# A change to a kernel

A Trainium2 kernel in raw Bass. Each change is traced through the code before it is run; then its result is given, and at the end why.

## The inputs

The reference program's inputs, by name, type and shape:

~~~text
x: float32 [8, 112, 256]
ctx_1024: float32 [8, 375, 256]
mask_Bx1xSxS2_ik1: int32 [8, 1, 112, 375]
L0_attn_Wa_w: float32 [256, 256]
L0_attn_Wa_b: float32 [256]
L0_attn_Wb_w: float32 [256, 256]
L0_attn_Wb_b: float32 [256]
L0_attn_Wo_w: float32 [256, 256]
L0_attn_Wo_b: float32 [256]
L0_attn_C_w: float32 [256, 256]
L0_attn_C_b: float32 [256]
L0_attn_ln_g: float32 [256]
L0_attn_ln_b: float32 [256]
L0_attn_f1_w: float32 [1024, 256]
L0_attn_f1_b: float32 [1024]
L0_attn_f2_w: float32 [256, 1024]
L0_attn_f2_b: float32 [256]
L0_attn_p_w: float32 [256, 256]
L0_attn_p_b: float32 [256]
L0_attn_head_weights: float32 [16]
L0_xattn_Wq: float32 [256, 256]
L0_xattn_bq: float32 [256]
L0_xattn_Wk: float32 [256, 256]
L0_xattn_bk: float32 [256]
L0_xattn_Wv: float32 [256, 256]
L0_xattn_bv: float32 [256]
L0_ffn_w_router: float32 [256, 8]
L0_ffn_w_gating: float32 [256, 8]
L0_ffn_w_gate: float32 [8, 256, 1024]
L0_ffn_w_up: float32 [8, 256, 1024]
L0_ffn_w_down: float32 [8, 1024, 256]
~~~

## The kernel

This version passes the check below. Parts that the changes do not touch are left out, as marked.

~~~python
import concourse.bass as bass
from concourse import mybir
from contextlib import ExitStack
F32 = mybir.dt.float32
F32R = mybir.dt.float32r
I32 = mybir.dt.int32
ALU = mybir.AluOpType
ACT = mybir.ActivationFunctionType
AX = mybir.AxisListType
B, S, D = 8, 112, 256
SK = 375
H, DH = 16, 16
P = 128
KB = D // P
T = B * S
HALF = T // 2
BH = B // 2
FF = 1024
NF = FF // P
E = 8
KT, NK = 125, 3
HH = H // KB
HG = 4
NG = H // HG
GP = HG * DH
MR = S + HH
VW = DH + 1
RING = 4
LEAD = RING - 1
LN_EPS = 1e-5
MASKED = -1e30
W_A, W_B, W_O, W_C, W_P, W_Q, W_K, W_V = range(8)
# ... lines 33 to 43 stand in the diff
    with ctx:
        def sb(name, shape, dt=F32, to=ctx):
            return to.enter_context(nc.sbuf_tensor(name, shape, dt))
        def sem(name):
            return ctx.enter_context(nc.semaphore(name))
        xs = sb("xs", [S, B, D])
        consts = sb("consts", [P, P + HG + HH])
        cols = sb("cols", [P, 18])
        rowv = sb("rowv", [KT, 7, D])
        wsq = sb("wsq", [P, 8, KB, D])
        wrt = sb("wrt", [P, KB, 2 * E])
        stats = sb("stats", [S, 4, B, 6])
        mv = sb("mv", [S, 4, B, 2])
        var = sb("var", [S, 4, B])
        rstd = sb("rstd", [S, 4, B])
        nhalf = sb("nhalf", [S, B])
        raw = sb("raw", [P, 2, 12 * D])
# ... lines 61 to 63 left out
        w2hi = sb("w2hi", [P, 2, NF // 2 * D], F32R, to=ffw)
        ffw.close()
        whi = sb("whi", [P, RING, 6 * P], F32R)
        wlo = sb("wlo", [P, RING, 6 * P], F32R)
        qhl = sb("qhl", [P, 2, KB, T], F32R)
        qhi, qlo = qhl[:, 0, :, :], qhl[:, 1, :, :]
        ident = consts[:, 0:P]
        headmask = consts[:, P:P + HG]
        rowmask = consts[:, P + HG:P + HG + HH]
        cw_dram = nc.dram_tensor("cw_dram", (E, T), F32, kind="Internal").ap()
        bank = ctx.enter_context(nc.psum_tensor("bank", [P, 8, 512], F32))
        one = ctx.enter_context(ExitStack())
        zt = sb("zt", [S, B, D], to=one)
        xn = sb("xn", [S, B, D], to=one)
        nT = sb("nT", [P, KB, T], to=one)
        aT = sb("aT", [P, KB, T], to=one)
        bT = sb("bT", [P, KB, T], to=one)
        hT = sb("hT", [P, KB, T], to=one)
        uT, qf = aT, bT
        uhi, ulo = qhi, qlo
        zb = sb("zb", [S, BH, D], to=one)
        bsum = sb("bsum", [S, D], to=one)
        fT = sb("fT", [P, 2, HALF], to=one)
        fhi = sb("fhi", [P, 2, HALF], F32R, to=one)
        flo = sb("flo", [P, 2, HALF], F32R, to=one)
        w2lo = sb("w2lo", [P, 2, NF // 2 * D], F32R, to=one)
        one.close()
        two = ctx.enter_context(ExitStack())
        weighed = sb("weighed", [MR, KB, HH, S], F32R, to=two)
        prob = sb("prob", [KT, KB, NK, HH * S], to=two)
        qb = [[], []]
        for part in ("high", "low"):
            qb[1].append(sb(f"qb1_{part}", [P, NG, HG, S], F32R, to=two))
        osum = sb("osum", [S, H], to=two)
        orec = sb("orec", [S, H], to=two)
        att = sb("att", [S, H, DH], to=two)
        smaxT = sb("smaxT", [MR, KB, S], to=two)
# ... lines 101 to 106 stand in the diff
        cxt = sb("cxt", [P, 2, KB, SK], to=two)
        keys = sb("keys", [P, 2, NG, SK + 1], F32R, to=two)
        qboth = sb("qboth", [P, 2, NG, S], to=two)
        vs = sb("vs", [KT, 2, NK, H, VW], to=two)
        mask_in = sb("mask_in", [S, 2, SK], I32, to=two)
# ... lines 112 to 134 stand in the diff
        in_ff = [sem(f"in_ff{n}") for n in range(2)]
        in_ctx = [sem(f"in_ctx{n}") for n in range(2)]
        in_mask = [sem(f"in_mask{n}") for n in range(2)]
        in_w = [sem(f"in_w{n}") for n in range(2)]
        out_cw, in_cw, out_done = sem("out_cw"), sem("in_cw"), sem("out_done")
        var_ready, rstd_ready, norm_ready = sem("var_ready"), sem("rstd_ready"), sem("norm_ready")
        dve_step = sem("dve_step")
        pool_step = sem("pool_step")
        turned, turned_out = sem("turned"), sem("turned_out")
# ... lines 144 to 153 left out
        qboth_ready, qb_ready, s_done, max_ready = (
            sem("qboth_ready"), sem("qb_ready"), sem("s_done"), sem("max_ready"))
        maxT_done, maxT_out, weighed_ready = sem("maxT_done"), sem("maxT_out"), sem("weighed_ready")
        st_done, exp_done, pv_done, o_out, o_step = (
            sem("st_done"), sem("exp_done"), sem("pv_done"), sem("o_out"), sem("o_step"))
        att_consts = sem("att_consts")
        passed = sem("passed")
        x3_float, x3_split, lg_done, soft_exp, lg_ready, cw_ready, cwT_done, cwT_ready = map(
            sem, ("x3_float", "x3_split", "lg_done", "soft_exp", "lg_ready", "cw_ready", "cwT_done", "cwT_ready"))
        w_hi, w_lo, g_done, u_done, silu_ready, h_float, hhi_ready, h_split = map(
            sem, ("w_hi", "w_lo", "g_done", "u_done", "silu_ready", "h_float", "hhi_ready", "h_split"))
# ... lines 165 to 171 left out
        def at(eng, s, count):
            eng.wait_ge(s, count + started(s))
# ... lines 174 to 180 left out
        def half(b):
            return slice(b * HALF, (b + 1) * HALF)
        def seq(b):
            return slice(b * S, (b + 1) * S)
        def pair(n):
            return bank[:, n:n + 2, 0:HALF]
# ... lines 187 to 197 left out
        def chunk(w, r, what):
            part = w[:, r, what * 2 * P:(what + 1) * 2 * P]
# ... lines 200 to 202 left out
        def _(sp):
            xv = x.rearrange("s (n b) d -> n s b d", n=2)
            sp.dma_start(xs[:, 0:BH, :], xv[0]).then_inc(in_x[0], 16)
            sp.dma_start(consts[:, :], constants).then_inc(in_consts, 16)
            sp.dma_start(cols[:, :], columns).then_inc(in_consts, 16)
            sp.dma_start(xs[:, BH:B, :], xv[1]).then_inc(in_x[1], 16)
            sp.dma_start(wsq[:, W_A:W_B + 1, :, :], square[:, W_A:W_B + 1, :, :]).then_inc(in_ab, 16)
            sp.dma_start(wsq[:, W_O:W_C + 1, :, :], square[:, W_O:W_C + 1, :, :]).then_inc(in_oc, 16)
            sp.dma_start(rowv[:, :, :], rows.rearrange("r d -> (r d)").partition_broadcast(KT)
                         .rearrange("s (r d) -> s r d", r=7)).then_inc(in_rows, 16)
            sp.dma_start(raw[:, 0, 0:KB * FF], ff1.rearrange("p k f -> p (k f)")).then_inc(in_ff[0], 16)
            sp.dma_start(raw[:, 1, 0:NF * D], ff2.rearrange("p n d -> p (n d)")).then_inc(in_ff[1], 16)
            sp.dma_start(wsq[:, W_K:W_V + 1, :, :], square[:, W_K:W_V + 1, :, :]).then_inc(in_kv, 16)
            def load_experts(e, s):
                f = slice(s * FF // 2, (s + 1) * FF // 2)
                n = slice(s * NF // 2, (s + 1) * NF // 2)
                sp.dma_start(raw_part(s, 0), gate_v[e, :, :, f]).then_inc(in_w[s], 16)
                sp.dma_start(raw_part(s, 1), up_v[e, :, :, f]).then_inc(in_w[s], 16)
                sp.dma_start(raw_part(s, 2), down_v[e, :, n, :]).then_inc(in_w[s], 16)
            def load_batch(b, s):
                sp.dma_start(cxt[:, s, :, :], context[b]).then_inc(in_ctx[s], 16)
                sp.dma_start(mask_in[:, s, :], mask[b]).then_inc(in_mask[s], 16)
            load_batch(0, 0)
            sp.dma_start(wsq[:, W_P:W_Q + 1, :, :], square[:, W_P:W_Q + 1, :, :]).then_inc(in_pq, 16)
            load_batch(1, 1)
            sp.dma_start(wrt[:, :, :], router).then_inc(in_router, 16)
            sp.wait_ge(ffw_hi, 4)
            sp.wait_ge(ffw_lo, 4)
            load_experts(0, 0)
            load_experts(0, 1)
            with sp.Fori(0, 3) as i:
# ... lines 234 to 239 stand in the diff
                    load_experts(e, s)
            ov = out.rearrange("b s d -> s b d")
            for n in range(4):
                sp.wait_ge(fin_out, n + 1)
                sp.dma_start(ov[:, 2 * n:2 * n + 2, :], xs[:, 2 * n:2 * n + 2, :]).then_inc(out_done, 16)
            sp.wait_ge(out_done, 64)
        @block.gpsimd
        def _(pool):
            count = [0]
            def link(ins):
                count[0] += 1
                ins.then_inc(pool_step, 1)
# ... lines 252 to 260 stand in the diff
            def weight_low(n, c):
                hi, lo = ((w1hi, w1lo), (w2hi, w2lo))[n]
                pool.wait_ge(ffw_hi, 2 * n + c + 1)
                pool.tensor_tensor(lo[:, c, :], raw[:, n, c * FF:(c + 1) * FF], hi[:, c, :].bitcast(F32),
                                   ALU.subtract).then_inc(ffw_lo, 1)
            def add_ln_b(h):
# ... lines 267 to 269 left out
                pool.tensor_tensor(zb[:, :, :], zt[:, h * BH:(h + 1) * BH, :],
                                   rowv[0:S, R_B, :].unsqueeze(1).to_broadcast([S, BH, D]), ALU.add)\
# ... lines 272 to 280 left out
            rsqrt(1, 0)
            weight_low(1, 1)
            add_ln_b(1)
            rsqrt(1, 1)
            for f in range(2 * NF):
                hidden_low(f)
                if f == NF + 4:
                    rsqrt(2, 0)
            def spread(b, s, k):
                pool.wait_ge(qboth_ready, b + 1)
                for part, dst in enumerate(qb[s]):
                    for g in (2 * k, 2 * k + 1):
                        q = qboth[:, part, g, :].unsqueeze(1).to_broadcast([P, HG, S])
                        m = headmask.unsqueeze(2).to_broadcast([P, HG, S])
                        pool.tensor_tensor(dst[:, g, :, :], q, m, ALU.mult).then_inc(qb_ready, 1)
            def weigh_rows(b, k, first=False):
                at(pool, maxT_out, 2 * b + k + 1)
                if not first:
                    at(pool, st_done, 6 * (b - 1) + 3 * (k + 1))
                for i in range(2):
                    heads = slice(i * HG, (i + 1) * HG)
                    v = smaxT[:, k, :].unsqueeze(1).to_broadcast([MR, HG, S])
                    m = rowmask[0:MR, heads].unsqueeze(2).to_broadcast([MR, HG, S])
                    pool.tensor_tensor(weighed[:, k, heads, :], v, m, ALU.mult).then_inc(weighed_ready, 1)
            spread(0, 0, 0)
            rsqrt(2, 1)
            spread(0, 0, 1)
            weigh_rows(0, 0, True)
            def attend(b, s):
                at(pool, st_done, 6 * (b - 1) + 3)
                spread(b + 1, 1 - s, 0)
                weigh_rows(b, 1)
# ... lines 313 to 340 stand in the diff
                split_low(1, n)
            def expert(e, more):
                accumulate(e - 1)
                for n in range(LEAD, NF):
                    split_low(e, n)
                if more:
                    for n in range(LEAD):
                        split_low(e + 1, n)
            with pool.Fori(1, E - 1) as e:
                expert(e, True)
            expert(E - 1, False)
            accumulate(E - 1)
        @block.scalar
        def _(act):
# ... lines 355 to 361 stand in the diff
            for h in range(2):
                for m in range(KB):
                    act.wait_ge(ab_done, 4 * h + m + 1)
                    act.activation(aT[:, m, half(h)], bank[:, 2 + m, 0:HALF], ACT.Tanh,
                                   bias=cols[:, C_A + m:C_A + m + 1]).then_inc(a_ready, 1)
            for n, hi in enumerate((w1hi, w2hi)):
                act.wait_ge(in_ff[n], 16)
                for c in range(2):
                    act.activation(hi[:, c, :], raw[:, n, c * FF:(c + 1) * FF], ACT.Copy).then_inc(ffw_hi, 1)
            def key_high(b, s, k, kbank=7):
                act.wait_ge(kv_done, 5 * b + k + 1)
                for i in range(2):
                    own = slice(i * GP, (i + 1) * GP)
                    ins = act.activation(keys[own, s, 2 * k + i, 0:SK], bank[own, kbank, 0:SK], ACT.Identity,
                                         bias=cols[own, C_K + k:C_K + k + 1])
                ins.then_inc(khi_ready, 1)
            key_high(0, 0, 0)
            act.wait_ge(h_ready, 4)
            turn_out(2, uT[:, :, half(0)])
            key_high(0, 0, 1, 6)
            def hidden_high(f):
                n = f % NF
# ... lines 384 to 391 left out
                act.activation(fhi[:, f % 2, :], fT[:, f % 2, :], ACT.Copy).then_inc(fhi_ready, 1)
            for f in range(2 * NF):
# ... lines 394 to 396 left out
                if f == NF + 6:
                    turn_out(4, nT[:, :, half(0)])
            def both(b):
                act.wait_ge(qb_ready, 8 * b)
                first_both(b)
            def first_both(b):
                for rows in (slice(0, GP), slice(GP, P)):
                    for i in range(2):
                        own = slice(i * GP, (i + 1) * GP)
                        ins = act.activation(qboth[rows, :, i:NG:2, :],
                                             qhl[own, :, :, bass.ds(b * S, S)].bitcast(F32), ACT.Copy)
                ins.then_inc(qboth_ready, 1)
            def max_out(b, k):
                at(act, maxT_done, 2 * b + k + 1)
                at(act, weighed_ready, 2 * (2 * b + k) - 2)
                act.activation(smaxT[:, k, :], bank[0:MR, 7, 0:S], ACT.Copy)\
                   .then_inc(maxT_out, 1)
            def exps(b, u):
                k, t = u // NK, u % NK
                at(act, st_done, 6 * b + u + 1)
                at(act, pv_done, 2 * b + k - 1)
                act.activation(prob[:, k, t, :].rearrange("p (g t) -> p g t", g=2),
                               bank[0:KT, 2 + 2 * (u % 2):4 + 2 * (u % 2), 0:HG * S], ACT.Exp).then_inc(exp_done, 1)
            act.wait_ge(q_ready, 1)
            first_both(0)
# ... lines 422 to 448 stand in the diff
                    act.wait_ge(in_w[n // 4], 48 * (e + 1))
                at(act, chunk_used, c + 1 - RING)
# ... lines 451 to 485 stand in the diff
        def _(dve):
            count = [0]
            def did(ins):
                count[0] += 1
                ins.then_inc(dve_step, 1)
# ... lines 491 to 498 stand in the diff
                for b in bs:
                    did(dve.bn_aggr(mv[:, ln, b, :], stats[:, ln, b, :]))
# ... lines 501 to 509 stand in the diff
            for h in range(2):
                dve.wait_ge(in_x[h], 16)
                statistics(0, h, xs)
                normalize(0, h, xs, xn)
                dve.sem_inc(norm_ready, 1)
            dve.wait_ge(in_rows, 16)
            did(dve.tensor_tensor(bsum[:, :], rowv[0:S, R_C, :], rowv[0:S, R_O, :], ALU.add))
            did(dve.tensor_tensor(xs[:, :, :], xs[:, :, :],
                                  rowv[0:S, R_P, :].unsqueeze(1).to_broadcast([S, B, D]), ALU.add))
            dve.wait_ge(in_consts, 32)
            dve.memset(vs[:, :, :, :, DH:VW], 1.0).then_inc(att_consts, 1)
            dve.memset(keys[:, :, :, SK:SK + 1].bitcast(F32), 0.0).then_inc(att_consts, 1)
            for h in range(2):
                for m in range(KB):
                    dve.wait_ge(ab_done, 4 * h + 2 + m + 1)
                    dve.tensor_scalar(bT[:, m, half(h)], bank[:, 4 + m, 0:HALF], cols[:, C_B + m:C_B + m + 1], None,
                                      ALU.add).then_inc(b_ready, 1)
                for m in range(KB):
                    dve.wait_ge(a_ready, 2 * h + m + 1)
                    first = aT[:, m, half(h)].rearrange("p (b t) -> p b t", b=BH)[:, :, 0:1]
                    did(dve.memset(first, 0.0))
                    sync()
                    dve.wait_ge(b_ready, 2 * h + m + 1)
                    dve.tensor_tensor_scan(hT[:, m, half(h)], aT[:, m, half(h)], bT[:, m, half(h)], 0.0,
                                           ALU.mult, ALU.add).then_inc(h_ready, 1)
            def key_low(b, s, k, kbank=7):
                dve.wait_ge(khi_ready, KB * b + k + 1)
                for i in range(2):
                    own, other = slice(i * GP, (i + 1) * GP), slice((1 - i) * GP, (2 - i) * GP)
                    ins = dve.scalar_tensor_tensor(
                        keys[other, s, 2 * k + i, 0:SK], bank[own, kbank, 0:SK], cols[own, C_K + k:C_K + k + 1],
                        keys[own, s, 2 * k + i, 0:SK].bitcast(F32), ALU.add, ALU.subtract)
                ins.then_inc(kv_out, 1)
            def values(b, s, t):
                dve.wait_ge(kv_done, 5 * b + KB + t + 1)
                dve.tensor_tensor(vs[:, s, t, :, 0:DH], bank[0:KT, 7, 0:D].rearrange("t (h d) -> t h d", h=H),
                                  rowv[:, R_V, :].rearrange("t (h d) -> t h d", h=H), ALU.add).then_inc(kv_out, 1)
            def z_of(h):
# ... lines 548 to 553 left out
                bs = slice(h * BH, (h + 1) * BH)
# ... lines 555 to 570 left out
            def split_u(h):
                dve.wait_ge(turned_out, 2 + h + 1)
# ... lines 573 to 576 left out
            def v_of(h):
                dve.wait_ge(f2_done, NF * (h + 1))
# ... lines 579 to 582 left out
            def x1_of(h):
# ... lines 584 to 591 left out
                dve.sem_inc(norm_ready, 1)
# ... lines 593 to 617 left out
            def mask_bias(b, s, loads, first=False):
                dve.wait_ge(in_mask[s], loads)
                if not first:
                    at(dve, st_done, 6 * (b - 1))
                dve.tensor_scalar(mbias[0:S, s, 0:SK], mask_in[:, s, :], 0.0, MASKED, ALU.is_equal, ALU.mult)\
                   .then_inc(mb_ready, 1)
                dve.wait_ge(mb_ready, b + 1)
                dve.tensor_reduce(some[:, s, :], mbias[0:S, s, 0:SK].bitcast(F32), AX.X, ALU.max).then_inc(mb_some, 1)
                dve.wait_ge(mb_some, 2 * b + 1)
                dve.tensor_scalar(some[:, s, :], some[:, s, :], -1.0, None, ALU.is_ge).then_inc(mb_some, 1)
            def row_max(b, s, h):
                at_all(dve, (s_done, H * b + h + 2), (max_ready, H * b + h),
                       *([(maxT_done, 2 * (b - 1) + h // HH + 1)] if h % HH == 0 else []))
                for i in range(2):
                    dve.tensor_tensor_reduce(out=scored[:, i, :], in0=bank[0:S, i, 0:SK],
                                             in1=mbias[0:S, s, 0:SK].bitcast(F32), scale=1.0, scalar=3 * MASKED,
                                             op0=ALU.add, op1=ALU.max,
                                             accum_out=smax[:, h // HH, S + h % HH + i:S + h % HH + i + 1])\
                       .then_inc(max_ready, 1)
            def output(b, s):
                at(dve, pv_done, 2 * b + 2)
                o = bank[0:S, 6, 0:H * VW].rearrange("s (h v) -> s h v", h=H)
                dve.reciprocal(orec[:, :], o[:, :, DH]).then_inc(o_step, 1)
                dve.wait_ge(o_step, 3 * b + 1)
                dve.tensor_scalar(osum[:, :], orec[:, :], some[:, s, :], None, ALU.mult).then_inc(o_step, 1)
                dve.wait_ge(o_step, 3 * b + 2)
                dve.tensor_tensor(att[:, :, :], o[:, :, 0:DH], osum[:, :].unsqueeze(2).to_broadcast([S, H, DH]),
                                  ALU.mult).then_inc(o_step, 1)
                dve.wait_ge(o_step, 3 * b + 3)
                xb = xs[:, bass.ds(b, 1), :].rearrange("s o d -> s (o d)")
                dve.tensor_tensor(xb, xb, att[:, :, :].rearrange("s h d -> s (h d)"), ALU.add).then_inc(o_out, 1)
            v_of(1)
            dve.tensor_copy(smax[:, :, 0:S], ident[0:S, 0:S].unsqueeze(1).to_broadcast([S, KB, S]))\
               .then_inc(att_consts, 1)
            dve.memset(mbias[96:MR, :, :].bitcast(F32), -1.0).then_inc(att_consts, 1)
            dve.wait_ge(att_consts, 4)
            mask_bias(0, 0, 16, True)
            x1_of(1)
            for n, h in enumerate(range(0, HH, 2)):
                row_max(0, 0, h)
# ... lines 658 to 698 stand in the diff
            sync()
            dve.tensor_tensor(lg[:, :, :, :].rearrange("s b j e -> s (b j) e"), logits.rearrange("s b j e -> s (b j) e"),
                              lmax[:, :, :].rearrange("s b j -> s (b j)").unsqueeze(2).to_broadcast([S, 2 * B, E]),
                              ALU.subtract).then_inc(lg_ready, 1)
            dve.wait_ge(soft_exp, 2)
# ... lines 704 to 707 left out
            did(dve.tensor_tensor(lg[:, :, :, :].rearrange("s b j e -> s (b j) e"),
                                  lg[:, :, :, :].rearrange("s b j e -> s (b j) e"),
                                  lsum[:, :, :].rearrange("s b j -> s (b j)").unsqueeze(2).to_broadcast([S, 2 * B, E]),
                                  ALU.mult))
            sync()
            did(dve.tensor_tensor(cw[:, :, :], lg[:, :, 0, :], lg[:, :, 1, :], ALU.mult))
            sync()
            did(dve.tensor_reduce(cws[:, :], cw[:, :, :], AX.X, ALU.add))
# ... lines 716 to 720 left out
            dve.tensor_tensor(cw[:, :, :], cw[:, :, :], cws[:, :].unsqueeze(2).to_broadcast([S, B, E]),
                              ALU.mult).then_inc(cw_ready, 1)
            def hidden(e, n):
                f = 8 * e + n
                at(dve, silu_ready, f + 1)
                dve.wait_ge(u_done, f + 1)
                at(dve, h_split, f)
                dve.tensor_tensor(hid[:, :].rearrange("p (h t) -> p h t", h=2), pair(2),
                                  sg[:, n % 2, :].rearrange("p (h t) -> p h t", h=2), ALU.mult).then_inc(h_float, 1)
                at(dve, h_float, f + 1)
                at(dve, chunk_used, f - 1)
                dve.tensor_copy(hhi[:, n % 2, :], hid[:, :]).then_inc(hhi_ready, 1)
                dve.wait_ge(hhi_ready, f + 1)
                dve.tensor_tensor(hlo[:, n % 2, :], hid[:, :], hhi[:, n % 2, :].bitcast(F32),
                                  ALU.subtract).then_inc(h_split, 1)
            def weigh(e, first=False):
                at(dve, chunk_used, 8 * e + 8)
                for m in range(KB):
                    if not first:
                        at(dve, acc_done, KB * (e - 1) + m + 1)
                    dve.tensor_tensor(yw[:, m, :].rearrange("p (h t) -> p h t", h=2), pair(4 + 2 * m),
                                      cwb[:, bass.ds(e, 1), :].rearrange("p o (h t) -> p (o h) t", h=2),
                                      ALU.mult).then_inc(y_out, 1)
            for n in range(NF):
                hidden(0, n)
            dve.wait_ge(in_cw, 16)
            weigh(0, True)
            with dve.Fori(1, E) as e:
                for n in range(NF):
                    hidden(e, n)
                weigh(e)
            for n in range(4):
                dve.wait_ge(fin_done, n + 1)
                dve.tensor_tensor(xs[:, 2 * n:2 * n + 2, :], bank[0:S, n, :].rearrange("s (b d) -> s b d", b=2),
                                  xs[:, 2 * n:2 * n + 2, :], ALU.add).then_inc(fin_out, 1)
        @block.tensor
# ... lines 757 to 768 stand in the diff
                turn(h, xn, h)
            pe.wait_ge(in_ab, 16)
            for h in range(2):
                pe.wait_ge(turned_out, h + 1)
                for j, w in enumerate((W_A, W_B)):
                    for m in range(KB):
                        if h:
                            pe.wait_ge((a_ready, b_ready)[j], m + 1)
                        for k in range(KB):
                            ins = mm(bank[:, 2 + 2 * j + m, 0:HALF], wsq[:, w, k, m * P:(m + 1) * P],
                                     nT[:, k, half(h)], start=k == 0, stop=k == KB - 1)
                        ins.then_inc(ab_done, 1)
            pe.wait_ge(in_oc, 16)
            for h in range(2):
                pe.wait_ge(h_ready, 2 * h + 2)
                pe.wait_ge(turned_out, 2)
                for b in range(BH):
                    o = bank[0:S, ZB[h] + b // 2, (b % 2) * D:(b % 2 + 1) * D]
                    for n, (src, w) in enumerate(((nT, W_O), (hT, W_C))):
                        for k in range(KB):
                            ins = mm(o, src[:, k, seq(h * BH + b)], wsq[:, w, k, :],
# ... lines 790 to 792 left out
            def three_passes(outs, pairs):
                for o, ps in zip(outs, pairs):
                    n = 3 * len(ps)
                    i = 0
                    for whi_, wlo_, mhi, mlo in ps:
                        for w, m in ((whi_, mhi), (whi_, mlo), (wlo_, mhi)):
                            last = mm(o, w, m, start=i == 0, stop=i == n - 1)
                            i += 1
                return last
# ... lines 802 to 826 left out
            def turn_x1(h):
                pe.wait_ge(norm_ready, 2 + h + 1)
                turn(4 + h, xn, h)
            def query(h, m):
                pe.wait_ge(turned_out, 4 + h + 1)
# ... lines 832 to 835 left out
            def key_value(b, s, g, loads=None, turned_before=True, kbank=7):
                if loads is not None:
                    pe.wait_ge(in_ctx[s], loads)
# ... lines 839 to 933 left out
            def attend(b, s, before, more, loads):
                def pair(h):
                    score(b, s, h)
                    score(b, s, h + 1)
# ... lines 938 to 951 left out
                pair(8)
# ... lines 953 to 956 left out
                pair(10)
# ... lines 958 to 960 left out
                pair(12)
                scores_t(b, s, 2, 0)
                former(4)
                pair(14)
                former(5)
                former(6)
                former(7)
                turn_max(b, 1, not more)
                scores_t(b, s, 2, 1)
                next_group(1)
# ... lines 971 to 976 stand in the diff
                next_pair(2)
                scores_t(b, s, 4, 0)
                now(2)
                scores_t(b, s, 4, 1)
                next_pair(4)
# ... lines 982 to 990 left out
                if more:
                    turn_max(b + 1, 0)
                scores_t(b, s, 5, 1)
            attend(0, 0, False, True, 16)
            with pe.Fori(0, 3) as i:
                for s in (1, 0):
# ... lines 997 to 1053 stand in the diff
                for m in range(KB):
                    at(pe, acc_done, KB * (E - 1) + m + 1)
                    for b in range(2):
                        ins = pe.transpose(bank[0:S, n, b * D + m * P:b * D + (m + 1) * P],
                                           acc[:, m, seq(2 * n + b)], ident)
                ins.then_inc(fin_done, 1)
def kernel(**inputs):
# ... lines 1061 to 1069 left out
    square = np.stack([in_blocks(w.T) for w in (
        block1("Wa_w"), block1("Wb_w"), block1("Wo_w"), block1("C_w"), block1("p_w"),
        get("L0_xattn_Wq"), get("L0_xattn_Wk"), get("L0_xattn_Wv"))], axis=1)
    columns = np.concatenate([v.reshape(-1, P).T for v in (
# ... lines 1074 to 1100 left out
~~~

## The check

Each version is built for the chip and then run in the instruction-level simulator with its race detector on. The run must end, and the outputs must be finite and agree with the reference within bounds. A version can fail by a data race, a semaphore race, a deadlock, NaN or inf, wrong values, a read of memory that it has not written, or a refusal by the build. The simulator fills memory that was never written with NaN and refuses most reads of bytes that still belong to an earlier tile. The race detector takes semaphore waits and drains, with what follows from them, as order. Queue order serves between TensorE's matmuls and transposes, except in the row-tile case below; on another engine it does not order a compute instruction's write after an earlier compute instruction's read, whatever the distance. It also counts as data races, when nothing orders them, two engines on one PSUM bank and 32-partition quadrant, reads included; two matmuls from different row tiles of one tiling mode into one bank and quadrant; and two Pool instructions in which different Q7 cores both read or both write the same 16 partitions, the cores being counted from each operand's start partition. A wait on an engine's compute instruction covers its earlier compute instructions. Most reads of SBUF or PSUM bytes last written under another tensor's name are refused, padding included.

## Change 1, to the kernel above

~~~diff
--- before.py
+++ after.py
@@ -33,11 +33,14 @@
 C_A, C_B, C_Q, C_K, C_F1, C_F2 = 0, 2, 4, 6, 8, 16
 R_C, R_O, R_HEAD, R_G, R_B, R_P, R_V = range(7)
 GATE_SCALE = 10.0 / (1.0 + 1.4901161193847656e-08)
-TB = (0, 6, 4, 2, 6, 4, 0, 2)
+TB = ((0, 1), (6, 7), (4, 5), (2, 3), (6, 7), (4, 5), (0, 1), (7, 1))
 ZB, FB, PB, QB = (0, 2), (4, 2), (4, 2), (4, 2)
 BESIDE = (2 * B * D + 4 * KB * T + BH * D + D + 6 * HALF + NF * D
           - (KB * HH * S + KB * NK * HH * S + 2 * NG * HG * S + 2 * H + H * DH
-             + 2 * (SK + 1) + KB * MR + 2 * SK + KB * S))
+             + 2 * (SK + 1) + KB * MR + 2 * SK + KB * S + B * D + KB * T))
+UNDER_X3 = (2 * B * D + 4 * KB * T + BH * D + D + 6 * HALF + NF * D - BESIDE
+            - (E * T + 5 * T + B * 2 * E + 4 * B + B * E + B + T))
+LN3_PARTS = (slice(0, BH), slice(BH, B - 1), slice(B - 1, B))
 LAG = 2
 def decoder_layer(nc, x, context, mask, square, ff1, ff2, columns, rows, router, gate, up, down, constants, out):
     ctx = ExitStack()
@@ -101,6 +104,8 @@
         mbias = sb("mbias", [MR, 2, SK + 1], F32R, to=two)
         smax = sb("smax", [S, KB, MR], to=two)
         scored = sb("scored", [S, 2, SK], to=two)
+        x3 = sb("x3", [S, B, D], to=two)
+        x3T = sb("x3T", [P, KB, T], to=two)
         sb("beside", [P, BESIDE], to=two)
         for part in ("high", "low"):
             qb[0].append(sb(f"qb0_{part}", [P, NG, HG, S], F32R, to=two))
@@ -112,23 +117,22 @@
         some = sb("some", [S, 2, 1], to=two)
         two.close()
         three = ctx.enter_context(ExitStack())
-        x3 = sb("x3", [S, B, D], to=three)
-        x3T = sb("x3T", [P, KB, T], to=three)
-        x3hi = sb("x3hi", [P, KB, T], F32R, to=three)
-        x3lo = sb("x3lo", [P, KB, T], F32R, to=three)
+        x3hi, x3lo = qhi, qlo
+        cwb = sb("cwb", [P, E, T], to=three)
+        sg = sb("sg", [P, 2, T], to=three)
+        hid = sb("hid", [P, T], to=three)
+        hhi = sb("hhi", [P, 2, T], F32R, to=three)
         lg = sb("lg", [S, B, 2, E], to=three)
         lmax = sb("lmax", [S, B, 2], to=three)
         lsum = sb("lsum", [S, B, 2], to=three)
         cw = sb("cw", [S, B, E], to=three)
         cws = sb("cws", [S, B], to=three)
         cwT = sb("cwT", [E, T], to=three)
-        cwb = sb("cwb", [P, E, T], to=three)
-        sg = sb("sg", [P, 2, T], to=three)
-        hid = sb("hid", [P, T], to=three)
-        hhi = sb("hhi", [P, 2, T], F32R, to=three)
+        sb("under_x3", [P, UNDER_X3], to=three)
         hlo = sb("hlo", [P, 2, T], F32R, to=three)
         yw = sb("yw", [P, KB, T], to=three)
         acc = sb("acc", [P, KB, T], to=three)
+        three.close()
         in_x = [sem(f"in_x{n}") for n in range(2)]
         in_consts, in_rows, in_ab, in_oc, in_pq, in_kv, in_router = map(
             sem, ("in_consts", "in_rows", "in_ab", "in_oc", "in_pq", "in_kv", "in_router"))
@@ -234,6 +238,11 @@
                 for s in range(2):
                     at_all(sp, (kv_done, 5 * (2 * i + s) + 5), (mb_ready, 2 * i + s + 1))
                     load_batch(2 * i + 2 + s, s)
+            sp.wait_ge(cwT_ready, 1)
+            sp.dma_start(cw_dram, cwT[:, :]).then_inc(out_cw, 16)
+            sp.wait_ge(out_cw, 16)
+            sp.dma_start(cwb[:, :, :].rearrange("p e t -> p (e t)"),
+                         cw_dram.rearrange("e t -> (e t)").partition_broadcast(P)).then_inc(in_cw, 16)
             with sp.Fori(1, E) as e:
                 for s in range(2):
                     at_all(sp, (w_hi, 8 * (e - 1) + 4 * s + 4), (w_lo, 8 * (e - 1) + 4 * s + 4))
@@ -252,9 +261,9 @@
                 pool.wait_ge(pool_step, count[0])
             begin(pool, weighed_ready, acc_done)
             link(pool.memset(nhalf[:, :], -0.5))
-            def rsqrt(ln, h):
-                pool.wait_ge(var_ready, 2 * ln + h + 1)
-                bs = slice(h * BH, (h + 1) * BH)
+            def rsqrt(ln, part, bs=None):
+                pool.wait_ge(var_ready, 2 * ln + part + 1)
+                bs = bs or slice(part * BH, (part + 1) * BH)
                 pool.tensor_tensor(rstd[:, ln, bs], var[:, ln, bs], nhalf[:, bs], ALU.pow).then_inc(rstd_ready, 1)
             rsqrt(0, 0)
             rsqrt(0, 1)
@@ -313,28 +322,29 @@
                 at(pool, st_done, 6 * b)
                 spread(b + 1, 1 - s, 1)
                 weigh_rows(b + 1, 0)
-            with pool.Fori(0, 3) as i:
-                for s in range(2):
-                    attend(2 * i + s, s)
-            attend(6, 0)
-            weigh_rows(7, 1)
             def split_low(e, n):
                 at(pool, w_hi, 8 * e + n + 1)
                 for what in range(3):
                     ins = pool.tensor_tensor(chunk(wlo, n % RING, what), raw_chunk(n // 4, n % 4, what),
                                              chunk(whi, n % RING, what).bitcast(F32), ALU.subtract)
                 ins.then_inc(w_lo, 1)
+            with pool.Fori(0, 3) as i:
+                for s in range(2):
+                    attend(2 * i + s, s)
+            attend(6, 0)
+            rsqrt(3, 0)
+            weigh_rows(B - 1, 1)
+            rsqrt(3, 1, LN3_PARTS[1])
+            for n in range(LEAD):
+                split_low(0, n)
+            rsqrt(3, 2, LN3_PARTS[2])
             def accumulate(e):
                 for m in range(KB):
                     at(pool, y_out, KB * e + m + 1)
                     at(pool, acc_done, KB * e + m)
                     pool.tensor_tensor(acc[:, m, :], acc[:, m, :], yw[:, m, :], ALU.add).then_inc(acc_done, 1)
-            for n in range(LEAD):
-                split_low(0, n)
             at(pool, o_out, B)
             link(pool.memset(acc[:, :, :], 0.0))
-            rsqrt(3, 0)
-            rsqrt(3, 1)
             for n in range(LEAD, NF):
                 split_low(0, n)
             for n in range(LEAD):
@@ -355,7 +365,12 @@
             begin(act, exp_done, maxT_out, silu_ready)
             def turn_out(n, dst):
                 act.wait_ge(turned, n + 1)
-                act.activation(dst, pair(TB[n]), ACT.Copy).then_inc(turned_out, 1)
+                if TB[n][1] == TB[n][0] + 1:
+                    ins = act.activation(dst, pair(TB[n][0]), ACT.Copy)
+                else:
+                    for k in range(KB):
+                        ins = act.activation(dst[:, k, :], bank[:, TB[n][k], 0:HALF], ACT.Copy)
+                ins.then_inc(turned_out, 1)
             turn_out(0, nT[:, :, half(0)])
             turn_out(1, nT[:, :, half(1)])
             act.wait_ge(in_consts, 32)
@@ -422,27 +437,6 @@
             turn_out(5, nT[:, :, half(1)])
             max_out(0, 0)
             act.wait_ge(q_ready, 2)
-            def attend(b, s, more):
-                if more:
-                    key_high(b + 1, 1 - s, 0)
-                exps(b, 0)
-                if more:
-                    both(b + 1)
-                exps(b, 1)
-                max_out(b, 1)
-                exps(b, 2)
-                if more:
-                    key_high(b + 1, 1 - s, 1)
-                exps(b, 3)
-                exps(b, 4)
-                if more:
-                    max_out(b + 1, 0)
-                exps(b, 5)
-            with act.Fori(0, 3) as i:
-                for s in range(2):
-                    attend(2 * i + s, s, True)
-            attend(6, 0, True)
-            attend(7, 1, False)
             def split_high(e, n):
                 c = 8 * e + n
                 if n % 4 == 0:
@@ -451,35 +445,59 @@
                 for what in range(3):
                     ins = act.activation(chunk(whi, n % RING, what), raw_chunk(n // 4, n % 4, what), ACT.Copy)
                 ins.then_inc(w_hi, 1)
-            for n in range(LEAD):
-                split_high(0, n)
-            turn_out(6, x3T[:, :, half(0)])
+            def attend(b, s, more):
+                if more:
+                    key_high(b + 1, 1 - s, 0)
+                exps(b, 0)
+                if more:
+                    both(b + 1)
+                exps(b, 1)
+                if not more:
+                    split_high(0, 0)
+                max_out(b, 1)
+                exps(b, 2)
+                if more:
+                    key_high(b + 1, 1 - s, 1)
+                exps(b, 3)
+                if not more:
+                    split_high(0, 1)
+                    turn_out(6, x3T[:, :, half(0)])
+                exps(b, 4)
+                if more:
+                    max_out(b + 1, 0)
+                else:
+                    split_high(0, 2)
+                exps(b, 5)
+            with act.Fori(0, 3) as i:
+                for s in range(2):
+                    attend(2 * i + s, s, True)
+            attend(6, 0, True)
+            attend(7, 1, False)
             turn_out(7, x3T[:, :, half(1)])
             act.wait_ge(lg_ready, 1)
             for j, scale in enumerate((1.0, GATE_SCALE)):
                 act.activation(lg[:, :, j, :], lg[:, :, j, :], ACT.Exp, scale=scale).then_inc(soft_exp, 1)
-            act.wait_ge(cwT_done, 1)
-            act.activation(cwT[:, :].rearrange("e (h t) -> e h t", h=2), bank[0:E, 5:7, 0:HALF], ACT.Copy)\
-               .then_inc(cwT_ready, 1)
-            act.wait_ge(cwT_ready, 1)
-            act.dma_start(cw_dram, cwT[:, :]).then_inc(out_cw, 16)
-            act.wait_ge(out_cw, 16)
-            act.dma_start(cwb[:, :, :].rearrange("p e t -> p (e t)"),
-                          cw_dram.rearrange("e t -> (e t)").partition_broadcast(P)).then_inc(in_cw, 16)
             def silu(e, n):
                 f = 8 * e + n
                 act.wait_ge(g_done, f + 1)
                 at(act, h_float, f - 1)
                 act.activation(sg[:, n % 2, :].rearrange("p (h t) -> p h t", h=2), pair(0), ACT.Silu)\
                    .then_inc(silu_ready, 1)
-            def expert(e, more):
+            def weights_out():
+                act.wait_ge(cwT_done, 1)
+                act.activation(cwT[:, :].rearrange("e (h t) -> e h t", h=2), bank[0:E, 6:8, 0:HALF], ACT.Copy)\
+               .then_inc(cwT_ready, 1)
+            def expert(e, more, first=False):
                 for n in range(NF):
                     silu(e, n)
+                    if first and n == 1:
+                        weights_out()
                     if n < NF - LEAD:
                         split_high(e, n + LEAD)
                     elif more:
                         split_high(e + 1, n + LEAD - NF)
-            with act.Fori(0, E - 1) as e:
+            expert(0, True, True)
+            with act.Fori(1, E - 1) as e:
                 expert(e, True)
             expert(E - 1, False)
         @block.vector
@@ -491,8 +509,10 @@
             def sync():
                 dve.wait_ge(dve_step, count[0])
             begin(dve, kv_out, max_ready, o_out, h_float, h_split, y_out)
-            def statistics(ln, h, src):
-                bs = range(h * BH, (h + 1) * BH)
+            def sequences(h, bs):
+                return range(bs.start, bs.stop) if bs else range(h * BH, (h + 1) * BH)
+            def statistics(ln, h, src, bs=None):
+                bs = sequences(h, bs)
                 for b in bs:
                     did(dve.bn_stats(stats[:, ln, b, :], src[:, b, :]))
                 sync()
@@ -501,9 +521,9 @@
                 sync()
                 dve.tensor_scalar(var[:, ln, bs.start:bs.stop], mv[:, ln, bs.start:bs.stop, 1], LN_EPS, None,
                                   ALU.add).then_inc(var_ready, 1)
-            def normalize(ln, h, src, dst):
+            def normalize(ln, h, src, dst, bs=None):
                 dve.wait_ge(rstd_ready, 2 * ln + h + 1)
-                for b in range(h * BH, (h + 1) * BH):
+                for b in sequences(h, bs):
                     did(dve.tensor_scalar(dst[:, b, :], src[:, b, :], mv[:, ln, b, 0:1], rstd[:, ln, b:b + 1],
                                           ALU.subtract, ALU.mult))
                 sync()
@@ -658,41 +678,51 @@
                 if n in (1, 2):
                     query(1, n - 1)
             split_q(1)
-            def attend(b, s, before, more, loads):
-                if more:
-                    key_low(b + 1, 1 - s, 0)
+            def attend(b, s, before, loads):
+                key_low(b + 1, 1 - s, 0)
                 for h in (8, 10, 12, 14):
                     row_max(b, s, h)
                 if before:
                     output(b - 1, 1 - s)
-                if more:
-                    mask_bias(b + 1, 1 - s, loads)
-                    key_low(b + 1, 1 - s, 1)
-                    row_max(b + 1, 1 - s, 0)
-                    values(b + 1, 1 - s, 0)
-                    row_max(b + 1, 1 - s, 2)
-                    row_max(b + 1, 1 - s, 4)
-                    values(b + 1, 1 - s, 1)
-                    row_max(b + 1, 1 - s, 6)
-                    values(b + 1, 1 - s, 2)
-            attend(0, 0, False, True, 16)
+                mask_bias(b + 1, 1 - s, loads)
+                key_low(b + 1, 1 - s, 1)
+                row_max(b + 1, 1 - s, 0)
+                values(b + 1, 1 - s, 0)
+                row_max(b + 1, 1 - s, 2)
+                row_max(b + 1, 1 - s, 4)
+                values(b + 1, 1 - s, 1)
+                row_max(b + 1, 1 - s, 6)
+                values(b + 1, 1 - s, 2)
+            attend(0, 0, False, 16)
             with dve.Fori(0, 3) as i:
                 for s in (1, 0):
                     b = 2 * i + 1 if s else 2 * i + 2
-                    attend(b, s, True, True, 16 * (i + 2))
-            attend(7, 1, True, False, None)
-            output(7, 1)
-            at(dve, o_out, B)
-            for h in range(2):
-                statistics(3, h, xs)
-                normalize(3, h, xs, x3)
+                    attend(b, s, True, 16 * (i + 2))
+            def ln3(part):
+                normalize(3, part, xs, x3, LN3_PARTS[part])
                 dve.sem_inc(norm_ready, 1)
-            for h in range(2):
+            def split_x3(h):
                 dve.wait_ge(turned_out, 6 + h + 1)
                 did(dve.tensor_copy(x3hi[:, :, half(h)], x3T[:, :, half(h)]))
                 sync()
                 dve.tensor_tensor(x3lo[:, :, half(h)], x3T[:, :, half(h)], x3hi[:, :, half(h)].bitcast(F32),
                                   ALU.subtract).then_inc(x3_split, 1)
+            at(dve, o_out, BH)
+            statistics(3, 0, xs, LN3_PARTS[0])
+            for h in range(HH, H, 2):
+                row_max(B - 1, 1, h)
+            ln3(0)
+            output(B - 2, 0)
+            at(dve, o_out, B - 1)
+            statistics(3, 1, xs, LN3_PARTS[1])
+            ln3(1)
+            dve.wait_ge(qboth_ready, B)
+            split_x3(0)
+            output(B - 1, 1)
+            at(dve, o_out, B)
+            statistics(3, 2, xs, LN3_PARTS[2])
+            ln3(2)
+            split_x3(1)
             dve.wait_ge(lg_done, 1)
             logits = bank[0:S, 4, 0:B * 2 * E].rearrange("s (b j e) -> s b j e", b=B, j=2)
             did(dve.tensor_reduce(lmax[:, :, :], logits, AX.X, ALU.max))
@@ -757,12 +787,13 @@
         def _(pe):
             begin(pe, st_done, pv_done, maxT_done, chunk_used)
             mm = pe.matmul
-            def turn(n, src, h):
+            def turn(n, src, h, some=range(BH)):
                 for k in range(KB):
-                    for b in range(BH):
-                        ins = pe.transpose(bank[:, TB[n] + k, b * S:(b + 1) * S],
+                    for b in some:
+                        ins = pe.transpose(bank[:, TB[n][k], b * S:(b + 1) * S],
                                            src[:, h * BH + b, k * P:(k + 1) * P], ident[0:S, 0:S])
-                ins.then_inc(turned, 1)
+                if some[-1] == BH - 1:
+                    ins.then_inc(turned, 1)
             pe.wait_ge(in_consts, 32)
             for h in range(2):
                 pe.wait_ge(norm_ready, h + 1)
@@ -971,6 +1002,9 @@
                 scores_t(b, s, 3, 0)
                 next_pair(0)
                 scores_t(b, s, 3, 1)
+                if not more:
+                    pe.wait_ge(norm_ready, 5)
+                    turn(6, x3, 0)
                 now(0)
                 next_group(2)
                 now(1)
@@ -997,57 +1031,75 @@
                     b = 2 * i + 1 if s else 2 * i + 2
                     attend(b, s, True, True, 16 * (i + 2))
             attend(7, 1, True, False, None)
+            pe.wait_ge(norm_ready, 6)
+            turn(7, x3, 1, range(BH - 1))
             weighted(7, 1, 1, range(HH))
-            for h in range(2):
-                pe.wait_ge(norm_ready, 4 + h + 1)
-                turn(6 + h, x3, h)
-            pe.wait_ge(in_router, 16)
-            pe.wait_ge(turned_out, 8)
-            for b in range(B):
-                for k in range(KB):
-                    ins = mm(bank[0:S, 4, b * 2 * E:(b + 1) * 2 * E], x3T[:, k, seq(b)], wrt[:, k, :],
-                             start=k == 0, stop=k == KB - 1)
-            ins.then_inc(lg_done, 1)
-            def gate_up(e, n, j):
+            def gates(h):
+                for b in range(h * BH, (h + 1) * BH):
+                    for k in range(KB):
+                        ins = mm(bank[0:S, 4, b * 2 * E:(b + 1) * 2 * E], x3T[:, k, seq(b)], wrt[:, k, :],
+                                 start=k == 0, stop=k == KB - 1)
+                if h:
+                    ins.then_inc(lg_done, 1)
+            def gate_up(e, n, j, halves=(0, 1)):
                 f = 8 * e + n
-                if j == 0:
-                    at(pe, w_lo, f + 1)
-                    at(pe, silu_ready, f)
-                else:
-                    at(pe, h_float, f)
+                if halves[0] == 0:
+                    if j == 0:
+                        at(pe, w_lo, f + 1)
+                        at(pe, silu_ready, f)
+                    else:
+                        at(pe, h_float, f)
                 wh, wl = chunk(whi, n % RING, j), chunk(wlo, n % RING, j)
-                ins = three_passes([bank[:, 2 * j + h, 0:HALF] for h in range(2)],
+                ins = three_passes([bank[:, 2 * j + h, 0:HALF] for h in halves],
                                    [[(wh[:, k, :], wl[:, k, :], x3hi[:, k, half(h)], x3lo[:, k, half(h)])
-                                     for k in range(KB)] for h in range(2)])
-                ins.then_inc((g_done, u_done)[j], 1)
-            def expert_down(e, n):
+                                     for k in range(KB)] for h in halves])
+                if halves[-1] == 1:
+                    ins.then_inc((g_done, u_done)[j], 1)
+            def expert_down(e, n, first=False):
                 at(pe, h_split, 8 * e + n + 1)
                 if n == 0:
                     at(pe, y_out, KB * e)
                 wh, wl = chunk(whi, n % RING, 2), chunk(wlo, n % RING, 2)
                 for m in range(KB):
+                    if first and m == 1:
+                        pe.wait_ge(cwT_ready, 1)
                     ms = slice(m * P, (m + 1) * P)
                     for h in range(2):
                         for i, (w, a) in enumerate(((wh, hhi), (wh, hlo), (wl, hhi))):
                             ins = mm(bank[:, 4 + 2 * m + h, 0:HALF], w[:, ms], a[:, n % 2, half(h)],
                                      start=n == 0 and i == 0, stop=n == NF - 1 and i == 2)
                 ins.then_inc(chunk_used, 1)
-            def expert(e, first=False):
+            def expert(e):
                 for n in range(NF):
                     gate_up(e, n, 0)
                     gate_up(e, n, 1)
                     if n:
                         expert_down(e, n - 1)
-                    if first and n == 0:
-                        pe.wait_ge(cw_ready, 1)
-                        for b in range(B):
-                            ins = pe.transpose(bank[0:E, 5 + b // BH, (b % BH) * S:(b % BH + 1) * S],
-                                               cw[:, b, :], ident[0:S, 0:S])
-                        ins.then_inc(cwT_done, 1)
-                        pe.wait_ge(cwT_ready, 1)
                 expert_down(e, NF - 1)
+            pe.wait_ge(in_router, 16)
+            pe.wait_ge(turned_out, 7)
+            gates(0)
+            pe.wait_ge(x3_split, 1)
+            gate_up(0, 0, 0, (0,))
+            gate_up(0, 0, 1, (0,))
+            pe.wait_ge(norm_ready, 7)
+            turn(7, x3, 1, range(BH - 1, BH))
+            pe.wait_ge(turned_out, 8)
+            gates(1)
             pe.wait_ge(x3_split, 2)
-            expert(0, True)
+            gate_up(0, 0, 0, (1,))
+            gate_up(0, 0, 1, (1,))
+            for n in range(1, NF):
+                gate_up(0, n, 0)
+                gate_up(0, n, 1)
+                if n == 1:
+                    pe.wait_ge(cw_ready, 1)
+                    for b in range(B):
+                        ins = pe.transpose(bank[0:E, 6 + b // BH, (b % BH) * S:(b % BH + 1) * S],
+                                           cw[:, b, :], ident[0:S, 0:S])
+                    ins.then_inc(cwT_done, 1)
+                expert_down(0, n - 1, n == 1)
+            expert_down(0, NF - 1)
             with pe.Fori(1, E) as e:
                 expert(e)
             for n in range(4):
~~~

### Trace

1. Hunks in diff order.
 - Constants: `TB` becomes pairs (turn 6 in banks 0,1; turn 7 in 7,1). `BESIDE` shrinks by B*D + KB*T; `UNDER_X3` and `LN3_PARTS` are new.
 - `two`: x3 and x3T move here, after scored.
 - `three`: x3hi/x3lo become qhi/qlo; cwb, sg, hid and hhi go first; under_x3 is a filler before hlo, yw, acc; three is closed.
 - SP: takes over the cw_dram/cwb DMAs (cwT_ready, out_cw, in_cw).
 - Pool: rsqrt takes a range; rsqrt(3,0..2) and split_low(0,0..2) come before the acc memset.
 - Scalar: turn_out accepts non-adjacent banks; split_high(0,0..2) and turn_out(6) enter attend(7); weights_out reads banks 6,7 after silu(0,1).
 - Vector: statistics/normalize take ranges; the tail of batch 7 is woven with three LN3 parts.
 - TensorE: turn 6 in attend(7); turn 7 in two portions; gates and the first gate_up split by halves; cw transposes into banks 6,7 at n == 1.

2. Layout, in words per partition from the common base. `one` up to w2lo is 4096+7168+1024+256+2688+2048 = 17280. The `two` items before x3 are 1792 weighed, 5376 prob, 3584 qb1, 32 osum and orec, 256 att, 224 smaxT, 752 mbias, 240 smax, 750 scored: 13006. By sizes alone, x3 is 13006..15054, x3T ..16846, beside is 434 and positive, and qb0 starts at 17280. In `three`, cwb 7168 + 4480 + 128 + 32 + 64 + 8 + 896 = 12776; UNDER_X3 = 17280-434-12776 = 4070, so by sizes alone hlo starts at 16846. Nothing in `three` that is written lies on x3 or x3T. Closed.

3. Are old readers gone before the `three` tensors are written? cwb lies on weighed and prob: its DMA waits `cwT_ready`, which follows `cwT_done`, which follows weighted(7,1,1) on TensorE. sg lies on qb1_high: silu(0,0) waits g_done, past every score. hid and hhi wait u_done. lg, lmax and cw lie on mbias slot 1 (11640..12016): lg_done follows TensorE's attention work, and `at(dve, o_out, B)` covers row_max(7). cwT lies on smax/scored: covered by cw_ready. acc (20430..22222) lies on qb0_low and cxt: `at(pool, o_out, B)`. x3 lies on fT, fhi, flo: v_of(1) waited f2_done. Each closes.

4. Do x3hi/x3lo overwrite a live query? The last reader of qhl is first_both for batch 7. `dve.wait_ge(qboth_ready, B)` waits 8, one per batch, before split_x3(0). The tensor name remains qhl. Closed.

5. LN3 indices. var_ready and rstd_ready for ln 3 use 7, 8, 9. norm_ready was 4 after x1_of(1); ln3 raises it to 5, 6, 7. Parts are sequences 0..3, 4..6, 7; output(6) precedes `at(dve, o_out, B - 1)`, and output(7) precedes `at(dve, o_out, B)`. Sequence reads of xs are covered.

6. Could TensorE's `pe.wait_ge(norm_ready, 5)` inside attend(7) hang? ln3(0) needs row_max(7, 8..14), whose scores were issued earlier by pair(8)..pair(14), and rsqrt(3,0), which Pool issues after attend(6,0). That Pool call needs st_done 36 and maxT_out 15, both reached before this place in attend(7). No cycle there.

7. Turn 6 writes banks 0,1. The last readers are row_max(7,1,14)'s reductions; ln3(0) comes later on VectorE, and its sync and `dve.sem_inc(norm_ready, 1)` follow. TensorE waits 5. Closed.

8. Turn 7, first portion: `pe.wait_ge(norm_ready, 6)` then `turn(7, x3, 1, range(BH - 1))`. With k = 0 it writes bank 7, with k = 1 bank 1. Bank 7: the last reader is max_out(7,1), raising maxT_out to 16. Pool's weigh_rows(7,1) waits 16, then rsqrt(3,1) gives rstd_ready 8, ln3(1) gives norm_ready 6. Closed for bank 7.

9. Bank 1 was filled by turn 6 and is read by ScalarE's `turn_out(6, x3T[:, :, half(0)])`, through pair(0), raising turned_out to 7. What orders that read before the k = 1 transposes?
 - By norm_ready 6: VectorE runs ln3(0), output(6), statistics(3,1), ln3(1). `dve.wait_ge(turned_out, 6 + h + 1)` lies in split_x3(0), after ln3(1). Nothing before it waits for `turned_out` 7.
 - By Pool: rsqrt(3,1) precedes split_low(0,0..2). Those wait w_hi 1..3, and only w_hi 3 follows turn_out(6). So Pool knows of turn_out(6) at rsqrt(3,2), which feeds norm_ready 7, not 6. The maxT_out 16 edge is from before exps(7,2).
 - By TensorE itself: `pe.wait_ge(turned_out, 7)` stands after `weighted(7, 1, 1, range(HH))`, hence after the write.

10. Could an exp_done wait cover it? ScalarE order in attend(7) is exps(3), split_high(0,1), turn_out(6), exps(4), split_high(0,2), exps(5). Any wait on exps(4), exp_done 47, would cover it. The exps alternate banks 2,3 and 4,5 by `2 + 2 * (u % 2)`, so scores_t for u = 5 reuses the banks of u = 3 and needs exp_done 46 only, which precedes turn_out(6). The now groups are for k = 0, needing exps 0..2; k = 1 is the weighted call after turn 7. The body of scores_t and lines 982-990 are left out; on the printed double buffering no 47 is required.

11. Result: the three transposes into bank 1, partitions 0..127, columns 0..335, are unordered with the ScalarE read of bank 1, columns 0..447. This is both a write over unread x3T data and a bank × quadrant conflict. The Trainium skill's PSUM page states that TensorE writing while ScalarE reads one bank × quadrant is not arbitrated and raises an error; it asks for a semaphore guard by bank.

12. Remaining places. gates(0) in bank 4: weighted needs exps(5) first. gate_up half 0 uses banks 0 and 2, after turned_out 7; half 1 uses 1 and 3, after turned_out 8. The unfinished turn 7 in banks 7 and 1 is not touched between. cw transposes in 6,7 follow cw_ready, which follows output(7) and turned_out 8; expert_down m = 1 waits `cwT_ready`. gate_up(0,1,1) needs h_float 1 from hidden(0,0), whose u_done 1 is already given. split_high(0,4) needs chunk_used 1 and comes after weights_out, which releases it. SP blocks on cwT_ready with expert 0 already loaded, so no hang.

13. Weighing: layout, aliases, counts and deadlock checks close. The fault left is bank 1 of turn 7 against turn_out(6), unordered on the printed lines; an unseen wait on turn_out(6) or on something after it, such as exps(4), would save it. The forecast is a data race, a PSUM bank conflict.

Verdict before the run: it fails with a data race (chance of passing: 20 in 100).

### Result

The version failed with a data race.

~~~text
PsumBankConflict: PSUM bank conflict (core 0): PE WRITE(bank) and the earlier Activation READ(bank) both use PSUM bank 1, partitions 0-31, and nothing orders them: the earlier instruction is Activation instruction #179 and engine PE is only synchronized with Activation instructions through #175.
Prior Instruction I-921 : ACT Activation wait:S[turned]>=7 out=[dt.float32@x3T_set:[[1792, 128], [896, 2], [1, 448]]] in=[dt.float32@bank_set:[[4096, 128], [512, 2], [1, 448]], 0, 1, 0] func=ActivationFunctionType.Copy  update:S[turned_out]++1
Current Instruction I-3329 :  PE Matmult out=[dt.float32@bank_set+512:[[4096, 128], [1, 112]]] in=[dt.float32@consts_set:[[140, 112], [1, 112]], dt.float32@x3_set+1152:[[2048, 112], [1, 128]]] start_tensor_calc=True stop_tensor_calc=True is_transpose=True tile_size=(128, 128) tile_position=(0, 0) 
~~~

## Trying a fix

Steps 9 to 11 found this. Activation #179 is `turn_out(6)`, waiting `turned` >= 7; the three copies of `split_high(0, 1)` put `exps(7, 3)` at #175. I-3329 is turn 7's first k = 1 transpose (bank_set+512, x3_set+1152). `turned_out` 7 must be awaited before it.

~~~diff
--- before.py
+++ after.py
@@ -1033,4 +1033,5 @@
             attend(7, 1, True, False, None)
             pe.wait_ge(norm_ready, 6)
+            pe.wait_ge(turned_out, 7)
             turn(7, x3, 1, range(BH - 1))
             weighted(7, 1, 1, range(HH))
@@ -1078,5 +1079,4 @@
                 expert_down(e, NF - 1)
             pe.wait_ge(in_router, 16)
-            pe.wait_ge(turned_out, 7)
             gates(0)
             pe.wait_ge(x3_split, 1)
~~~

The moved wait orders `turn_out(6)` before all of turn 7, and queue order still carries it to `gates(0)`. No cycle appears: `turn_out(6)` needs turn 6, `exps(7, 3)` and `split_high(0, 1)`, whose TensorE inputs were issued inside `attend(7)`. Counts and space are unchanged. The second portion of turn 7 follows the same wait. What remains is a fault behind this one, in the new overlays or the left-out lines; the printed orders there appear to close. Chance of passing: 84 in 100.

The patched version passed the check.

The run confirms that the moved wait clears the conflict and that no further fault shows in the check; it does not confirm the patch on a chip, where it was not run. The patch cures the fault. It gives up one overlap: turn 7's first portion can no longer run before `turn_out(6)` has finished. Its k = 0 transposes into bank 7 wait too, although only the k = 1 transposes into bank 1 need the wait. The printed lines show no second place to mend.

## Why change 1 failed

A quadrant of a PSUM bank may be written anew only after the other engine's read of it, and the wait must stand before the first new write. Before the change `TB` put turn 6 in banks 0 and 1 and turn 7 in banks 2 and 3, so no wait between them was needed. `TB[7]` as `(7, 1)` took that away. By the Trainium skill's PSUM page, a TensorE write and a ScalarE read at once in one bank and quadrant can also return wrong data.

The trace in hindsight. The forecast was right. Step 9 decided it. Step 10 rested partly on left-out lines: the body of `scores_t` could have held a wait on exps(4), and the message settles that doubt. Step 12's claims that depend on unprinted waits, such as "weighted needs exps(5) first", agree with the passing of the patched version but are not shown line by line. One number in step 6 is too low, without consequence: Pool's attend(6,0) ends in `weigh_rows(b + 1, 0)`, which for batch 7 waits for `st_done` 6 * 6 + 3 = 39, not 36; TensorE gives that count in attend(6), so the step's conclusion stands.

To carry over. When a transpose or matmul is moved earlier or given another bank, and so reuses a PSUM bank and quadrant that another engine evacuates, check that a wait on that evacuation, or on something ordered after it, stands before the first new write, not merely before the later use of the evacuated data.
